# A change to a kernel

A Trainium2 kernel in raw Bass. Each change is traced through the code before it is run; then its result is given, and at the end why.

## The inputs

The reference program's inputs, by name, type and shape:

~~~text
x: float32 [16, 64, 256]
ctx_2048: float32 [16, 64, 256]
_lenS2: int32 [16]
mask_BxS2_bk0: bool [16, 64]
mask_BxS2_ik0: int32 [16, 64]
g_xattn: float32 [4]
g_ffn: float32 [4]
L0_xattn_w_q: float32 [256, 256]
L0_xattn_b_q: float32 [256]
L0_xattn_w_k: float32 [256, 256]
L0_xattn_b_k: float32 [256]
L0_xattn_w_v: float32 [256, 256]
L0_xattn_b_v: float32 [256]
L0_xattn_w_k_img: float32 [256, 256]
L0_xattn_b_k_img: float32 [256]
L0_xattn_w_v_img: float32 [256, 256]
L0_xattn_b_v_img: float32 [256]
L0_xattn_w_o: float32 [256, 256]
L0_xattn_b_o: float32 [256]
L0_xattn_g_q: float32 [256]
L0_xattn_g_k: float32 [256]
L0_xattn_g_k_img: float32 [256]
L0_ffn_A: float32 [8, 64, 256]
L0_ffn_B: float32 [8, 256, 64]
L0_ffn_Wr: float32 [8, 256]
L0_ffn_br: float32 [8]
L1_ffn_gate_w: float32 [16, 256]
L1_ffn_expert_gate_up: float32 [16, 352, 256]
L1_ffn_expert_down: float32 [16, 256, 176]
L1_ffn_shared_gate_up: float32 [1408, 256]
L1_ffn_shared_down: float32 [256, 704]
L1_ffn_shared_gate_vec: float32 [1, 256]
L2_xattn_Wq: float32 [256, 256]
L2_xattn_bq: float32 [256]
L2_xattn_Wk: float32 [256, 256]
L2_xattn_bk: float32 [256]
L2_xattn_Wv: float32 [256, 256]
L2_xattn_bv: float32 [256]
L2_xattn_Wo: float32 [256, 256]
L2_xattn_bo: float32 [256]
L2_xattn_ln_gamma: float32 [256]
L2_xattn_ln_beta: float32 [256]
L2_xattn_residual_scale: float32 []
L2_ffn_W1: float32 [1024, 256]
L2_ffn_W2: float32 [256, 1024]
L2_ffn_W3: float32 [1024, 256]
L3_xattn_Wq: float32 [256, 256]
L3_xattn_Wk: float32 [256, 256]
L3_xattn_Wv: float32 [256, 256]
L3_ffn_gate_w: float32 [32, 256]
L3_ffn_gate_bias: float32 [32]
L3_ffn_fc1_w: float32 [128, 256]
L3_ffn_fc2_w: float32 [256, 128]
L3_ffn_w1: float32 [32, 128, 128]
L3_ffn_w2: float32 [32, 128, 128]
L3_ffn_shared_up_w: float32 [512, 256]
L3_ffn_shared_down_w: float32 [256, 512]
~~~

## The kernel

This version passes the check below. Parts that the changes do not touch are left out, as marked.

~~~python
from contextlib import ExitStack, contextmanager
import numpy as np
import concourse.bass as bass
from concourse import mybir
# ... lines 5 to 10 stand in the diff
ACT = mybir.ActivationFunctionType
AX = mybir.AxisListType
P = 128
B, S, D = 16, 64, 256
TOK = B * S
NT = TOK // P
KC = D // P
BT = P // S
HALF = 512
# ... lines 20 to 26 left out
C1 = -(-(E1 * I1 + SI1) // P)
H2 = 1024
C2 = H2 // P
# ... lines 30 to 41 left out
def columns(pack):
    at, out = 0, {}
# ... lines 44 to 50 left out
W1COLS = KC * 2 * P + D
W2COLS = KC * 2 * P
W3COLS = P + LAT3
class Chain:
    def __init__(self, eng, sem):
        self.eng, self.sem, self.n, self.i, self.per = eng, sem, 0, None, 0
    def value(self):
        return self.n if self.i is None else self.i * self.per + self.n
    def link(self, ins):
        ins.then_inc(self.sem, 1)
        self.n += 1
        self.eng.wait_ge(self.sem, self.value())
    @contextmanager
    def loop(self, start, end, per):
        base = self.n
        with self.eng.Fori(start, end) as i:
# ... lines 67 to 70 left out
def flamingo_kernel(nc, x_in, ctx_in, ctxT_in, rows_in, early_in, late_in, w1_in, w2_in, w3_in,
                    mask1_in, mask2_in, identb_in, sel0_in, sel1_in, sel3_in, out):
    with ExitStack() as stack:
        def sb(name, shape, dt=F32):
# ... lines 75 to 91 stand in the diff
        wring = sb("wring", [P, 2, W1COLS])
# ... lines 93 to 99 stand in the diff
        sel0 = sb("sel0", [3 * E0, E0 * R0], BF16)
        sel1 = sb("sel1", [3 * EP1, C1 * P], BF16)
        sel3 = ctx[:, :, :].rearrange("p t n -> p (t n)").bitcast(BF16)[0:3 * E3, :]
        m8 = sb("m8", [P, NT, S], U8)
        m32 = kpair[:, 16 * NT * E3:18 * NT * E3].bitcast(I32).rearrange("p (t s) -> p t s", t=NT)
        mraw = sb("mraw", [P, B], I32)
        hi2 = sb("hi2", [P, B])
# ... lines 107 to 112 left out
        ss, ssv = (cr[:, n * NT * 32:(n + 1) * NT * 32].rearrange("p (t n) -> p t n", t=NT) for n in range(2))
# ... lines 114 to 127 left out
        g3 = kpair[:, SCR + 7 * NT * E3:SCR + 9 * NT * E3].bitcast(BF16)[:, 0:NT * 3 * E3]
        cm = sbuf_h[:, 0, :].bitcast(I32)
        ps = stack.enter_context(nc.psum_tensor("ps", [P, 8, 512], F32))
# ... lines 131 to 133 left out
        def L(name):
            a, n = LCOL[name]
            return late[:, a:a + n]
        def R(name):
            a, n = RCOL[name]
            return rows[:, a:a + n]
# ... lines 140 to 146 stand in the diff
        q16 = qT[:, :, :].rearrange("p c n -> p (c n)").bitcast(F16).rearrange("p (i c n) -> p i c n", i=2, c=KC)
        Vp = vpair[:, 0:B * 272].rearrange("p (b j h e) -> p b j h e", b=B, j=8, h=2)
        Vq = vpair[:, 0:B * 288].rearrange("p (b j h e) -> p b j h e", b=B, j=16, h=2)
        def tok(t):
# ... lines 151 to 184 stand in the diff
            sp.dma_start(ctxT[:, :, :], ctxT_in).then_inc(s_ctxT, 16)
            sp.dma_start(rows[:, :], rows_in.partition_broadcast(P)).then_inc(s_rows, 16)
            sp.dma_start(late[:, :], late_in).then_inc(s_late, 16)
            for dst, src in ((identb[:, :], identb_in), (sel0[:, :], sel0_in), (sel1[:, :], sel1_in),
# ... lines 189 to 207 stand in the diff
                sp.wait_ge(Fs[8]["resid"], t + 1)
                sp.dma_start(out[:, t, :], x[:, t, :]).then_inc(s_out, 16)
            sp.wait_ge(s_out, 16 * NT)
        @block.gpsimd
        def _(pool):
            ch = Chain(pool, s_pool)
            pool.dma_start(x[:, :, :], x_in).then_inc(s_x, 16)
            pool.memset(mhalf[:, :], -0.5).then_inc(s_cst, 1)
            def block_diagonal(v, e, first):
# ... lines 217 to 222 left out
                for h in range(2):
                    pool.memset(v[h * S:(h + 1) * S, :, :, h, e:e + 1].rearrange("p b j e -> p b (j e)"), 1.0).then_inc(
# ... lines 225 to 227 left out
            def rsqrt(out_ap, tmp, src, mul, eps, n, done):
                ch.link(pool.tensor_scalar(tmp, src, mul, eps, ALU.mult, ALU.add))
                pool.tensor_tensor(out_ap, tmp, mhalf[:, 0:n], ALU.pow).then_inc(done, 1)
# ... lines 231 to 233 left out
                    rsqrt(rstd[:, t:t + 1], ve[:, t:t + 1], mv[:, t, 1:2], 1.0, 1e-5, 1, ln_rstd)
            def rms_0(first):
                for q in range(2):
                    pool.wait_ge(A[0]["ss"], first + 4 * q + 4)
# ... lines 238 to 243 stand in the diff
                    if first + t >= 2:
                        pool.wait_ge(A[6]["sum"], first + t - 1)
                    pool.tensor_tensor(junk[:, t % 2, :], buf[:, t, :], buf[:, t, :], ALU.mult).then_inc(A[6]["sq"], 1)
            ln(0)
            rms_0(0)
            rms_0(NT)
            for l in range(1, NL):
                if l == 5:
                    for t in range(NT):
                        pool.wait_ge(A[4]["dvar"], t + 1)
                        rsqrt(rstd[:, t:t + 1], ve[:, t:t + 1], mv[:, t, 1:2], 1.0, 1e-5, 1, A[4]["drstd"])
                        if t >= 1:
                            pool.wait_ge(ln_var, NT * l + t)
                            rsqrt(rstd[:, t - 1:t], ve[:, t - 1:t], mv[:, t - 1, 1:2], 1.0, 1e-5, 1, ln_rstd)
# ... lines 258 to 268 stand in the diff
                        v = dst.rearrange("p (a two n) -> p a two n", two=2, n=n)
                        for k, op in enumerate((ALU.add, ALU.subtract)):
# ... lines 271 to 276 stand in the diff
        @block.tensor
        def _(pe):
            def mm(o, lhsT, rhs, start=True, stop=True):
                return pe.matmul(o, lhsT, rhs, start=start, stop=stop, skip_group_check=True)
            def rows_by_width(bank, actT, t, w):
                for k in range(KC):
                    ins = mm(ps[:, bank, 0:D], actT[:, k, tok(t)], w[:, k, :], k == 0, k == KC - 1)
                return ins
            def layernorm_T(l):
                for k in range(NT // 2):
# ... lines 287 to 291 left out
                    ins.then_inc(ln_Tfull, 1)
            def xT_ready(l, tiles):
                pe.wait_ge(ln_xT, (NT // 2) * l + (tiles + 1) // 2)
            def project(a, actT, w, first, l):
                for t in range(NT):
                    if first:
                        xT_ready(l, t + 1)
                    if t >= 4:
                        pe.wait_ge(a["raw"], first + t - 3)
# ... lines 301 to 399 left out
            def logits(l, w, e):
# ... lines 401 to 405 left out
            def up2(o, w, half):
                for k in range(KC):
                    ins = mm(o, w[:, k, :], xT[:, k, half * HALF:(half + 1) * HALF], k == 0, k == KC - 1)
                return ins
            def down_tokens(hid, half, w, first):
                for q in range(4):
                    t = 4 * half + q
                    ins = mm(ps[:, t // 2, (t % 2) * D:(t % 2 + 1) * D], hid[:, q * P:(q + 1) * P], w,
                             first and t % 2 == 0, True)
                return ins
# ... lines 416 to 418 left out
            def run_units(units, up, down):
                groups = units // 4
                def group(base, low, last, first):
                    for k in range(4):
                        if not (last and k == 3):
                            up(base + (k + 1), low + k + 1, (k + 1) % 4)
                        down(base + k, low + k, k, first and k < 2)
                up(0, 0, 0)
                group(0, 0, groups == 1, True)
                if groups > 2:
                    with pe.Fori(1, groups - 1) as i:
                        group(i * 4, 4, False, False)
                if groups > 1:
                    group(4 * (groups - 1), 4 * (groups - 1), True, False)
# ... lines 433 to 456 left out
            for t in range(NT):
# ... lines 458 to 463 left out
                if t % 4 == 3:
                    ins.then_inc(a2["sc_full"], 1)
            pe.wait_ge(a2["shift"], 2)
            for s in range(NT + 1):
                if s < NT:
                    pe.wait_ge(a2["p_ready"], 2 * (s // 4) + 2)
                    if s >= 2:
                        pe.wait_ge(a2["pT_ready"], s - 1)
                    pe.transpose(ps[:, 6 + s % 2, 0:P], probs[:, 0, tok(s)], ident).then_inc(a2["pT_full"], 1)
                t = s - 1
                if t >= 0:
                    pe.wait_ge(a2["pT_ready"], t + 1)
                    if t >= 2:
                        pe.wait_ge(a2["resid"], t - 1)
                    mm(ps[:, 4 + t % 2, 0:D], probs[:, 1, (t % 2) * P:(t % 2 + 1) * P], ctx[:, t, :]
                       ).then_inc(a2["pv_full"], 1)
# ... lines 480 to 495 stand in the diff
                else:
                    chunk = sel1[:, bass.ds((n - k) * (P // 2) + c * P, P)]
# ... lines 498 to 506 stand in the diff
                    for half in range(2):
                        for k in range(KC):
                            ins = mm(ps[:, 4 + 2 * c + half, :], w[:, k, c * P:(c + 1) * P],
# ... lines 510 to 520 stand in the diff
            pe.wait_ge(a["v_done"], B)
            projection_T(kc(L("wq2")), xT, 4)
            pe.wait_ge(a["q_ready"], 4)
            for s in range(NT + 2):
                t = s
                if t < NT:
                    pe.wait_ge(a["k_ready"], 8)
                    if t >= 1:
                        pe.wait_ge(a["sc_free"], t)
# ... lines 530 to 536 left out
                    ins.then_inc(a["sc_full"], 1)
                t = s - 2
                if t >= 0:
                    if t >= 2:
                        pe.wait_ge(a["resid"], t - 1)
                    out_T(a, t, 6 + t % 2)
                t = s - 1
                if 0 <= t < NT:
                    pe.wait_ge(a["p_ready"], t + 1)
                    if t >= 2:
                        pe.wait_ge(a["o_norm"], t - 1)
                    PT = probs[:, t % 2, 0:1024].rearrange("p (j c n) -> p j c n", j=4, c=KC)
                    pv(a, t, 4 + t % 2, lambda n, b: PT[:, n % 4, n // 4, b * S:(b + 1) * S], Vp, 8, 34)
                t = s - 2
                if t >= 0:
# ... lines 552 to 572 stand in the diff
            layernorm_T(6)
            project(a, xT, L("wq3"), NT, 6)
            transpose_normed(a, k_tok, 0)
            transpose_normed(a, q_tok, NT)
            pe.wait_ge(a["masked"], 2)
            pe.wait_ge(a["T_done"], 2 * NT)
            for s in range(NT + 1):
                t = s
                if t < NT:
                    for j in range(4):
                        if t >= 1:
                            pe.wait_ge(a["p_ready"], 4 * (t - 1) + j + 1)
                        g = slice(32 * j, 32 * j + 32)
                        for c in range(KC):
                            for u in range(2):
                                for b in range(BT):
                                    at = (2 * c + u) * P + b * S
# ... lines 590 to 593 left out
                        ins.then_inc(a["sc_full"], 1)
                t = s - 1
                if t >= 0:
                    pe.wait_ge(a["p_ready"], 4 * t + 4)
# ... lines 598 to 648 left out
        def _(act):
            def copy(o, i):
                return nc.scalar.activation(o, i, ACT.Copy)
            def layernorm_evac(l):
                for k in range(NT // 2):
                    act.wait_ge(ln_Tfull, (NT // 2) * l + k + 1)
                    copy(xT[:, :, 2 * k * P:2 * (k + 1) * P].rearrange("p c (t n) -> p t c n", t=2),
                         ps[:, k, :].rearrange("p (t c n) -> p t c n", t=2, c=KC)).then_inc(ln_xT, 1)
            def keys_masked(K, t, heads, mask, src):
                for h in range(heads):
                    ins = nc.scalar.activation(K[:, :, BT * t:BT * t + BT, h, :], src, ACT.Copy,
                                               scale=mask[:, h:h + 1])
# ... lines 661 to 698 left out
            for s in range(NT + 3):
                t = s
                if t < NT:
                    for j in range(4):
                        act.wait_ge(a["sc_free"], 4 * t + j + 1)
                        v = probs[:, t % 2, j * D:(j + 1) * D]
                        nc.scalar.activation(v, v, ACT.Exp, scale=0.25).then_inc(a["p_ready"], 1)
                t = s - 1
                if 0 <= t < NT:
                    act.wait_ge(a["pT_full"], 2 * t + 1)
                    if t >= 2:
                        act.wait_ge(a["pv_full"], t - 1)
                    copy(probs[:, t % 2, 1024:1536], ps[:, 4, :]).then_inc(a["pT_act"], 1)
# ... lines 712 to 714 left out
            def gates_evac(l, e):
                f = Fs[l]
                act.wait_ge(f["gT_full"], 1)
                copy(gT[0:3 * e, :], ps[:, 1, :].bitcast(BF16)[0:3 * e, :]).then_inc(f["gT_ready"], 1)
            def run_units(units, one):
                for k in range(4):
                    one(k, k, k)
                with act.Fori(1, units // 4) as i:
                    for k in range(4):
                        one(i * 4 + k, 4 + k, k)
            def unit(f, func, bank, o_free):
                def one(n, low, k):
                    act.wait_ge(f["up"], n + 1)
                    if low >= 2:
# ... lines 729 to 734 stand in the diff
            nc.scalar.activation(lb[:, 0:NT * E0], la[:, 0:NT * E0], ACT.Exp).then_inc(f["e"], 1)
            gates_evac(1, E0)
            for n in range(FF[1]):
                unit(f, ACT.Copy, lambda k: 4 + 2 * (k % 2), "h")(n, n, n)
            layernorm_evac(2)
            pd = probs[:, 0, 0:NT * P].rearrange("p (t n) -> p t n", t=NT)
            sv = cr[:, :].rearrange("p (t n) -> p t n", t=NT)
            for half in range(2):
                act.wait_ge(a2["shift"], half + 1)
                for b in range(BT):
                    r, ts = slice(b * S, (b + 1) * S), slice(4 * half, 4 * half + 4)
                    nc.scalar.activation(pd[r, ts, b * S:(b + 1) * S], sv[r, ts, :], ACT.Exp,
                                         scale=D ** -0.5).then_inc(a2["p_ready"], 1)
            for t in range(NT):
                act.wait_ge(a2["pT_full"], t + 1)
                if t >= 2:
                    act.wait_ge(a2["pv_full"], t - 1)
                copy(probs[:, 1, (t % 2) * P:(t % 2 + 1) * P], ps[:, 6 + t % 2, 0:P]).then_inc(a2["pT_ready"], 1)
            f = Fs[3]
            layernorm_evac(3)
            lg17 = lg[:, 0:NT * (E1 + 1)].rearrange("p (t e) -> p t e", t=NT)
            act.wait_ge(f["lread"], 1)
# ... lines 757 to 764 stand in the diff
                act.wait_ge(a["kq_done"], g + 1)
                src = sbuf_s[:, g % 2, :]
# ... lines 767 to 776 stand in the diff
                if t < NT:
                    act.wait_ge(a["sc_free"], t + 1)
                    v = probs[:, t % 2, 0:1024]
                    nc.scalar.activation(v, v, ACT.Exp, scale=0.25).then_inc(a["p_ready"], 1)
# ... lines 781 to 788 stand in the diff
            by_tokens(a, q_tok, NT)
            for t in range(2 * NT):
                act.wait_ge(a["T_full"], t + 1)
                copy((k16 if t < NT else q16)[:, 0, :, tok(t % NT)],
                     ps[:, 4 + t % 4, 0:D].rearrange("p (c n) -> p c n", c=KC)).then_inc(a["hi"], 1)
            for t in range(NT):
                for j in range(4):
                    act.wait_ge(a["sc_full"], 4 * t + j + 1)
                    if t >= 2:
                        act.wait_ge(a["pv_full"], t - 1)
                    nc.scalar.activation(probs[:, t % 2, j * 512:(j + 1) * 512], ps[:, j, :], ACT.Exp,
                                         scale=8 ** -0.5).then_inc(a["p_ready"], 1)
            f = Fs[7]
            layernorm_evac(7)
            act.wait_ge(f["logits"], 1)
            nc.scalar.activation(lb[:, :], ps[:, 0, 0:NT * E3], ACT.Exp, scale=-1.0).then_inc(f["e"], 1)
            for half in range(2):
                act.wait_ge(s_lat, half + 1)
                copy(qT[:, 0, half * HALF:(half + 1) * HALF], ps[:, 2 + half, :]).then_inc(s_latE, 1)
            gates_evac(7, E3)
            run_units(FF[7], unit(f, ACT.Relu, lambda k: 4 + 2 * (k % 2), "h"))
            act.wait_ge(f["down"], FF[7])
            for half in range(2):
                copy(qT[:, 1, half * HALF:(half + 1) * HALF], ps[:, half, :]).then_inc(s_yl, 1)
# ... lines 813 to 815 left out
        def _(v):
# ... lines 817 to 828 left out
                    v.tensor_tensor(buf[:, t, :], ps[:, 4 + t % 4, 0:D], bias, ALU.add).then_inc(a["raw"], 1)
# ... lines 830 to 856 left out
            def values(a, V, e, bias):
                for b in range(B):
                    v.wait_ge(a["v_full"], b + 1)
                    for h in range(2):
                        r = slice(h * S, (h + 1) * S)
                        src = ps[r, 4 + b % 4, 0:D // 2].rearrange("p (j e) -> p j e", e=e)
                        dst = V[r, b, :, h, 0:e]
# ... lines 864 to 870 left out
            def gate(l):
                return tg[:, (l // 2 if l % 2 == 0 else 4 + l // 2):][:, 0:1]
# ... lines 873 to 892 left out
            def residual(l, t, done, src, scalar):
                link(v.scalar_tensor_tensor(out=x[:, t, :], in0=src, scalar=scalar, in1=x[:, t, :], op0=ALU.mult,
                                            op1=ALU.add))
# ... lines 896 to 902 stand in the diff
                ln_stats(0, t)
                if t >= 2:
                    ln_norm(0, t - 2)
# ... lines 906 to 915 left out
            for s in range(NT + 4):
                t = s
                if t < NT:
                    for j in range(4):
                        v.wait_ge(a["sc_full"], 4 * t + j + 1)
                        if t >= 2 and j == 0:
                            v.wait_ge(a["pT_full"], 2 * (t - 1))
# ... lines 923 to 925 left out
                        v.tensor_tensor(probs[:, t % 2, j * D:(j + 1) * D].rearrange("p (h s) -> p h s", s=S), sc,
                                        mj.unsqueeze(2).to_broadcast([P, 4, S]), ALU.subtract).then_inc(a["sc_free"], 1)
# ... lines 928 to 930 left out
                    v.tensor_copy(probs[:, t % 2, 1536:2048], ps[:, 5, :]).then_inc(a["pT_dve"], 1)
                t = s - 2
                if 0 <= t < NT:
                    v.wait_ge(a["pv_full"], t + 1)
                    head_norm(a, t, 6, 16, 16, False).then_inc(a["o_norm"], 1)
                t = s - 3
                if 0 <= t < NT:
                    v.wait_ge(a["o_proj"], t + 1)
# ... lines 939 to 947 left out
            def split(g, e, f):
# ... lines 949 to 951 left out
                link(v.tensor_tensor(r1, g, gv[:, :, 0, :], ALU.subtract))
                link(v.tensor_copy(gv[:, :, 1, :], r1))
                link(v.tensor_tensor(r2, r1, gv[:, :, 1, :], ALU.subtract))
                v.tensor_copy(gv[:, :, 2, :], r2).then_inc(f["gates"], 1)
            def run_units(units, one):
                for k in range(4):
                    one(k, k, k)
# ... lines 959 to 969 stand in the diff
            v.wait_ge(f["logits"], 1)
            lgv, lav, lbv, lcv, ldv = (view(b_, E0) for b_ in (lg, la, lb, lc, ld))
            link(v.tensor_tensor(lgv, ps[:, 0, 0:NT * E0].rearrange("p (t e) -> p t e", t=NT),
                                 R("br0").unsqueeze(1).to_broadcast([P, NT, E0]), ALU.add))
            link(v.tensor_reduce(red[:, :], lgv, AX.X, ALU.max))
            v.tensor_tensor(lav, lgv, over(red[:, :], E0), ALU.subtract).then_inc(f["lread"], 1)
            v.wait_ge(f["lread"], 1)
# ... lines 977 to 986 left out
            def one_1(n, low, k):
                v.wait_ge(f["act"], n + 1)
                v.wait_ge(f["cw"], n + 1)
                if low >= 2:
                    v.wait_ge(f["down"], n - 1)
# ... lines 992 to 1022 left out
            f3 = Fs[3]
# ... lines 1024 to 1030 left out
            v.tensor_copy(lg17, ps[:, 0, 0:NT * (E1 + 1)].rearrange("p (t e) -> p t e", t=NT)).then_inc(f3["lread"], 1)
# ... lines 1032 to 1036 left out
            v.tensor_tensor(lbv, lg17[:, :, 0:E1], over(t8[:, :, 8 - TOP1], E1), ALU.subtract).then_inc(f3["lread"], 1)
# ... lines 1038 to 1042 left out
            v.wait_ge(f3["e"], 2)
# ... lines 1044 to 1050 left out
            split(ld24, EP1, f3)
            def one_3(n, low, k):
                v.wait_ge(f3["act"], n + 1)
                if low >= 1:
                    v.wait_ge(f3["h"], n)
                v.tensor_tensor(sbuf_t[:, k % 2, :], sbuf_s[:, k % 2, :], ps[:, 4 + (3 * k + 1) % 4, :],
                                ALU.mult).then_inc(f3["mid"], 1)
                v.wait_ge(f3["mid"], n + 1)
                v.wait_ge(f3["cw"], n + 1)
                if low >= 2:
# ... lines 1061 to 1066 stand in the diff
            bqk = L("bqk2")
            link(v.tensor_scalar(hi2[:, :], mraw[:, :], 0.5, 400.0, ALU.is_gt, ALU.mult))
            link(v.tensor_scalar(hi2[:, :], hi2[:, :], -200.0, None, ALU.add))
            link(v.tensor_scalar(rs[:, :], R("rs2"), 0.0, 0.3, ALU.max, ALU.min))
            for g in range(4):
                c = g // 2
                v.wait_ge(a["kq_full"], g + 1)
                if g >= 2:
                    v.wait_ge(a["k_ready"], 2 * (g - 1))
                dst = sbuf_s[:, g % 2, :]
                link(v.tensor_scalar(dst, ps[:, 4 + g, :], bqk[:, KC + c:KC + c + 1], None, ALU.add))
                clean(dst, HALF).then_inc(a["kq_done"], 1)
            values(a, Vp, 16, R("bv2"))
            v.wait_ge(a["v_done"], B)
            for at in range(0, B * 272, HALF):
                n = min(HALF, B * 272 - at)
                link(clean(vpair[:, at:at + n], n))
            for g in range(4):
                c, half = g // 2, g % 2
                v.wait_ge(a["kq_full"], 4 + g + 1)
# ... lines 1087 to 1092 stand in the diff
                    v.wait_ge(a["sc_full"], t + 1)
                    if t >= 2:
                        v.wait_ge(a["pv_full"], t - 1)
                    for b in range(BT):
                        ins = v.tensor_scalar(
                            probs[:, t % 2, 0:1024].rearrange("p (j c b n) -> p j c b n", j=4, c=KC, b=BT)[:, :, :, b, :],
                            ps[:, 0:4, 0:D].rearrange("p j (c b n) -> p j c b n", c=KC, b=BT)[:, :, :, b, :],
                            hi2[:, BT * t + b:BT * t + b + 1], -200.0, ALU.min, ALU.max)
                    ins.then_inc(a["sc_free"], 1)
                t = s - 1
                if 0 <= t < NT:
                    v.wait_ge(a["pv_full"], t + 1)
                    head_norm(a, t, 4 + t % 2, 16, 16, True).then_inc(a["o_norm"], 1)
                t = s - 2
                if 0 <= t < NT:
                    v.wait_ge(a["o_proj"], t + 1)
# ... lines 1109 to 1113 left out
                    v.bn_aggr(mv[:, t, :], st[:, t, :]).then_inc(a["dvar"], 1)
                t = s - 3
                if 0 <= t < NT:
                    d = junk[:, t % 2, :]
                    v.wait_ge(a["drstd"], t + 1)
                    link(v.tensor_scalar(d, d, mv[:, t, 0:1], rstd[:, t:t + 1], ALU.subtract, ALU.mult))
                    link(v.tensor_tensor(d, d, R("gamma2"), ALU.mult))
                    link(v.tensor_tensor(d, d, R("beta2"), ALU.add))
                    residual(4, t, a["resid"], d, gate(4))
# ... lines 1123 to 1128 stand in the diff
                if low >= 2:
# ... lines 1130 to 1135 stand in the diff
            v.wait_ge(s_vq, 2)
            sums_6(a, 0)
            values(a, Vq, 8, None)
            normalize_6(a, k_tok, 0)
            sums_6(a, NT)
            def remainders(first, dst):
                for t in range(NT):
                    v.wait_ge(a["hi"], first + t + 1)
                    v.tensor_tensor(dst[:, 1, :, tok(t)], ps[:, 4 + t % 4, 0:D].rearrange("p (c n) -> p c n", c=KC),
                                    dst[:, 0, :, tok(t)], ALU.subtract).then_inc(a["T_done"], 1)
            remainders(0, k16)
            normalize_6(a, q_tok, NT)
            v.wait_ge(a["T_done"], NT)
            for half in range(2):
# ... lines 1150 to 1155 left out
                ins.then_inc(a["masked"], 1)
            remainders(NT, q16)
            for t in range(NT + 1):
                if t < NT:
                    v.wait_ge(a["pv_full"], t + 1)
                    link(head_norm(a, t, 4 + t % 2, 32, 8, False))
                    v.sem_inc(a["o_norm"], 1)
# ... lines 1163 to 1230 left out
def kernel(**inputs):
# ... lines 1232 to 1246 left out
    rows_d = dict(bq0=a["L0_xattn_b_q"], bk0=a["L0_xattn_b_k_img"], bv0=even_odd(a["L0_xattn_b_v_img"], 16), bo0=a["L0_xattn_b_o"],
# ... lines 1248 to 1250 left out
                  gates=np.concatenate([a["g_xattn"], a["g_ffn"]]), first8=first8, lower4=lower4)
# ... lines 1252 to 1258 left out
    had = np.ones((1, 1), f)
    while had.shape[0] < P:
        had = np.block([[had, had], [had, -had]])
    kv3 = np.concatenate([a["L3_xattn_Wk"], a["L3_xattn_Wv"]])
    col = lambda b: b.reshape(KC, P).T
    late_d = dict(
# ... lines 1265 to 1268 left out
        had=had, w2f=wT(a["L2_ffn_W2"]), wk3=wT(kv3[0::2]), wq3=wT(a["L3_xattn_Wq"]), wv3=wT(even_odd(kv3[1::2].T, 8).T),
# ... lines 1270 to 1285 left out
    def selector(expert_of, e):
        one = (expert_of[None, :] == np.arange(e)[:, None])
# ... lines 1288 to 1305 left out
~~~

## The check

Each version is built for the chip and then run in the instruction-level simulator with its race detector on. The run must end, and the outputs must be finite and agree with the reference within bounds. A version can fail by a data race, a semaphore race, a deadlock, NaN or inf, wrong values, a read of memory that it has not written, or a refusal by the build. The simulator fills memory that was never written with NaN and refuses most reads of bytes that still belong to an earlier tile.

## Change 1, to the kernel above

~~~diff
--- before.py
+++ after.py
@@ -5,6 +5,7 @@
 F32 = mybir.dt.float32
 BF16 = mybir.dt.bfloat16
 F16 = mybir.dt.float16
+F32R = mybir.dt.float32r
 I32 = mybir.dt.int32
 U8 = mybir.dt.uint8
 ALU = mybir.AluOpType
@@ -75,17 +76,21 @@
             return stack.enter_context(nc.sbuf_tensor(name, shape, dt))
         def sem(name):
             return stack.enter_context(nc.semaphore(name))
+        def sb_twice(name, shape):
+            with nc.sbuf_tensor(name, shape, F32) as full:
+                pass
+            return full, sb(name + "_r", shape, F32R)
         x = sb("x", [P, NT, D])
-        xn = sb("xn", [P, NT, D])
+        xn, xn_r = sb_twice("xn", [P, NT, D])
         xT = sb("xT", [P, KC, TOK])
         ctx = sb("ctx", [P, NT, D])
         ctxT = sb("ctxT", [P, KC, TOK])
-        qT = sb("qT", [P, KC, TOK])
+        qT, qT_r = sb_twice("qT", [P, KC, TOK])
         k_tok = qT[:, :, :].rearrange("p c (t n) -> p (c t) n", n=D)
         q_tok = xn
-        kpair = sb("kpair", [P, KC * B * 4 * S])
+        kpair, kpair_r = sb_twice("kpair", [P, KC * B * 4 * S])
         vpair = sb("vpair", [P, B * 288])
-        probs = sb("probs", [P, 2, 2048])
+        probs, probs_r = sb_twice("probs", [P, 2, 2048])
         rows = sb("rows", [P, RN])
         early = sb("early", [P, EN])
         late = sb("late", [P, LN_])
@@ -93,7 +98,7 @@
         sbuf_s = sb("act_s", [P, 2, HALF])
         sbuf_t = sb("mid_t", [P, 2, HALF])
         junk, oN = sbuf_t[:, 0, :].rearrange("p (a n) -> p a n", a=2), sbuf_t[:, 1, :].rearrange("p (a n) -> p a n", a=2)
-        sbuf_h = sb("hid_h", [P, 2, HALF])
+        sbuf_h, hid_r = sb_twice("hid_h", [P, 2, HALF])
         oT = sbuf_h[:, 1, :].rearrange("p (a n) -> p a n", a=2)
         gT = sb("gT", [3 * E3, TOK], BF16)
         identb = sb("identb", [P, P], BF16)
@@ -140,7 +145,17 @@
         def kc(ap):
             return ap.rearrange("p (k n) -> p k n", k=KC)
         ident = E("ident")
-        w2h = probs[:, 0, :]
+        w2h = kpair[:, 0:C2 * D]
+        s3 = probs_r[:, :, :].rearrange("p a n -> p (a n)")
+        s5 = kpair_r[:, 4096:8192]
+        W_ = W1COLS
+        WH, WL, HH = ({l: r[:, a:b].rearrange("p (c n) -> p c n", c=2) for l, r in ((3, s3), (5, s5))}
+                      for a, b in ((0, 2 * W_), (2 * W_, 4 * W_), (4 * W_, 4 * W_ + 2 * HALF)))
+        HL = hid_r
+        XH = qT_r
+        XL = {3: xn_r[:, :, :].rearrange("p t n -> p (t n)").rearrange("p (c n) -> p c n", c=KC),
+              5: kpair_r[:, 0:KC * TOK].rearrange("p (c n) -> p c n", c=KC)}
+        yT = qT
         Kp = kpair[:, 0:KC * B * 2 * S].rearrange("p (c b h s) -> p c b h s", c=KC, b=B, h=2)
         Kq = kpair[:, :].bitcast(F16).rearrange("p (i c b m s) -> p i c b m s", i=2, c=KC, b=B, m=4)
         k16 = probs[:, 1, :].bitcast(F16).rearrange("p (i c n) -> p i c n", i=2, c=KC)
@@ -151,34 +166,31 @@
             return slice(t * P, (t + 1) * P)
         s_x, s_ctxT, s_early, s_rows, s_late, s_misc, s_out = map(sem, (
             "x_landed", "ctxT_landed", "early_landed", "rows_landed", "late_landed", "misc_landed", "out_stored"))
-        s_dve, s_pool, s_act = sem("dve_chain"), sem("pool_chain"), sem("act_chain")
+        s_dve, s_pool = sem("dve_chain"), sem("pool_chain")
         s_cst = sem("consts_ready")
         s_tanh = sem("tanh_ready")
         ln_var, ln_rstd, ln_xn, ln_Tfull, ln_xT = map(sem, (
             "ln_variance", "ln_rstd", "ln_normed", "ln_transposed", "ln_xT"))
         w2_bf, w2_mm, w2_ev = sem("w2_butterfly"), sem("w2_hadamard"), sem("w2_ready")
-        A = {}
-        for l in (0, 4, 6):
-            A[l] = {n: sem(f"a{l}_{n}") for n in (
-                ["v_full", "v_done", "q_ready", "k_ready", "sc_full", "sc_free", "p_ready", "pv_full", "o_norm",
-                 "oT_full", "oT_ready", "o_proj", "resid"]
-                + (["pr_full", "raw", "ss", "rms", "normed", "T_full", "T_done"] if l != 4 else
-                   ["kq_full", "kq_done"])
-                + (["pT_full", "pT_act", "pT_dve"] if l == 0 else [])
-                + (["sq", "sum", "hi", "masked"] if l == 6 else []) + (["dvar", "drstd"] if l == 4 else []))}
-        a2 = {n: sem(f"a2_{n}") for n in ("sc_full", "shift", "p_ready", "pT_full", "pT_ready", "pv_full", "resid")}
-        Fs = {}
-        for l in (1, 3, 5, 7, 8):
-            Fs[l] = {n: sem(f"f{l}_{n}") for n in (
-                ["up", "act", "h", "down", "resid"]
-                + (["cw"] if l in (1, 3, 7) else []) + (["mid"] if l in (3, 7) else [])
-                + (["logits", "e", "gates", "gT_full", "gT_ready", "lread"] if l in (1, 3, 7) else [])
-                + (["land0", "land1"] if l in (3, 5, 7) else []))}
+        class Named(dict):
+            def __init__(self, prefix):
+                super().__init__()
+                self.prefix = prefix
+            def __missing__(self, name):
+                self[name] = sem(self.prefix + name)
+                return self[name]
+        A = {l: Named(f"attention{l}_") for l in (0, 4, 6)}
+        a2 = Named("attention2_")
+        Fs = {l: Named(f"ffn{l}_") for l in (1, 3, 5, 7, 8)}
         s_lat, s_latE, s_yl = sem("lat_full"), sem("lat_ready"), sem("y_ready")
         s_vq = sem("vq_cleared")
         s_sel3 = sem("sel3_landed")
         block = stack.enter_context(nc.Block())
         FF = {1: 8, 3: 2 * C1, 5: 2 * C2, 7: 2 * E3, 8: 2 * C3S}
+        def down_weights(l, i, c):
+            if l == 3:
+                return wring[:, c, W2COLS:W1COLS]
+            return L("w2f")[:, (slice(c * D, (c + 1) * D) if isinstance(i, int) else bass.ds(i * (2 * D) + c * D, D))]
         @block.sync
         def _(sp):
             sp.dma_start(early[:, :], early_in).then_inc(s_early, 16)
@@ -189,19 +201,24 @@
                              (m8[:, :, :], mask1_in), (mraw[:, :], mask2_in),
                              (ctx[:, :, :], ctx_in)):
                 sp.dma_start(dst, src).then_inc(s_misc, 16)
-            before = None
             for l, w, cols, chunks in ((3, w1_in, W1COLS, C1), (5, w2_in, W2COLS, C2), (7, w3_in, W3COLS, E3)):
                 f = Fs[l]
-                if before is not None:
-                    sp.wait_ge(Fs[before]["down"], FF[before])
+                if l > 3:
+                    before = Fs[l - 2]
+                    sp.wait_ge(before["up_lo"], C1 if l == 5 else C2)
                     if l == 5:
+                        sp.wait_ge(before["down_lo"], C1)
                         sp.dma_start(sel3, sel3_in).then_inc(s_sel3, 16)
-                before = l
                 for c in range(2):
                     sp.dma_start(wring[:, c, 0:cols], w[c]).then_inc(f[f"land{c}"], 16)
                 with sp.Fori(1, chunks // 2) as i:
                     for c in range(2):
-                        sp.wait_ge(f["down"], i * 4 + (2 * c - 2))
+                        if l == 7:
+                            sp.wait_ge(f["down"], i * 4 + (2 * c - 2))
+                        else:
+                            sp.wait_ge(f["up_lo"], i * 2 + (c - 1))
+                        if l == 3:
+                            sp.wait_ge(f["down_lo"], i * 2 + (c - 1))
                         sp.dma_start(wring[:, c, 0:cols], w[bass.ds(i * 2 + c, 1)].rearrange("o p n -> (o p) n")
                                      ).then_inc(f[f"land{c}"], 16)
             for t in range(NT):
@@ -238,6 +255,24 @@
                     r = slice(4 * q, 4 * q + 4)
                     rsqrt(ssr[:, first // NT, r], ssv[:, first // NT, r], ss[:, first // NT, r], 1.0 / D, 1e-6, 4,
                           A[0]["rms"])
+            def split_weights(l, chunks, first=True, others=True):
+                f = Fs[l]
+                def one(c, at, down):
+                    pool.wait_ge(f["up_hi"], at + 1)
+                    pool.tensor_tensor(WL[l][:, c, 0:W2COLS], wring[:, c, 0:W2COLS], WH[l][:, c, 0:W2COLS],
+                                       ALU.subtract).then_inc(f["up_lo"], 1)
+                    pool.wait_ge(f["up_lo"], at + 1)
+                    pool.wait_ge(f["down_hi"], at + 1)
+                    pool.tensor_tensor(WL[l][:, c, W2COLS:W1COLS], down, WH[l][:, c, W2COLS:W1COLS],
+                                       ALU.subtract).then_inc(f["down_lo"], 1)
+                    pool.wait_ge(f["down_lo"], at + 1)
+                if first:
+                    for c in range(2):
+                        one(c, c, down_weights(l, 0, c))
+                if others:
+                    with pool.Fori(1, chunks // 2) as i:
+                        for c in range(2):
+                            one(c, i * 2 + c, down_weights(l, i, c))
             def squares_6(buf, first):
                 for t in range(NT):
                     pool.wait_ge(A[6]["raw"], first + t + 1)
@@ -258,11 +293,15 @@
                     pool.wait_ge(ln_var, NT * l + NT)
                     rsqrt(rstd[:, NT - 1:NT], ve[:, NT - 1:NT], mv[:, NT - 1, 1:2], 1.0, 1e-5, 1, ln_rstd)
                     block_diagonal(Vq, 8, False)
+                    split_weights(5, C2, first=False)
                 else:
                     ln(l)
-                if l == 3:
+                if l == 4:
+                    split_weights(5, C2, others=False)
+                if l == 1:
                     pool.wait_ge(s_late, 16)
-                    src, dst = L("w2f"), w2h[:, :]
+                    pool.wait_ge(A[0]["sc_full"], 4 * NT)
+                    src, dst = L("w2f"), w2h
                     for stage in range(3):
                         n = (1 << stage) * D
                         u = src.rearrange("p (a two n) -> p a two n", two=2, n=n)
@@ -271,6 +310,14 @@
                             pool.tensor_tensor(v[:, :, k, :], u[:, :, 0, :], u[:, :, 1, :], op).then_inc(w2_bf, 1)
                         pool.wait_ge(w2_bf, 2 * stage + 2)
                         src, dst = dst, src
+                if l == 3:
+                    for k in range(4):
+                        pool.wait_ge(Fs[3]["x_hi"], k + 1)
+                        q = slice(k * D, (k + 1) * D)
+                        pool.tensor_tensor(XL[3][:, :, q], xT[:, :, q], XH[:, :, q], ALU.subtract).then_inc(
+                            Fs[3]["x_lo"], 1)
+                        pool.wait_ge(Fs[3]["x_lo"], k + 1)
+                    split_weights(3, C1)
                 if l == 6:
                     squares_6(k_tok, 0)
                     squares_6(q_tok, NT)
@@ -480,16 +527,46 @@
             f3 = Fs[3]
             layernorm_T(3)
             logits(3, kc(L("gate1")), E1 + 1)
+            pe.wait_ge(w2_bf, 6)
+            for n in range(4):
+                mm(ps[:, 4 + n, :], L("had"), w2h[:, n * 512:(n + 1) * 512]).then_inc(w2_mm, 1)
             gates_T(3, EP1)
-            ring1 = [wring[:, c, 0:KC * 2 * P].rearrange("p (k g n) -> p k g n", k=KC, g=2) for c in range(2)]
+            def chunk_of(n, k):
+                return n // 2 if isinstance(n, int) else n // 2
+            def gate_up(l, o, c, g, half):
+                w = [W[l][:, c, 0:W2COLS].rearrange("p (k g n) -> p k g n", k=KC, g=2)[:, :, g, :] for W in (WH, WL)]
+                for n, (wi, xs) in enumerate(((w[1], XH), (w[0], XL[l]), (w[0], XH))):
+                    for k in range(KC):
+                        ins = mm(o, wi[:, k, :], xs[:, k, half * HALF:(half + 1) * HALF], n == 0 and k == 0,
+                                 n == 2 and k == KC - 1)
+                return ins
+            def down_T(l, n, k, first):
+                f, c, half = Fs[l], k // 2, k % 2
+                pe.wait_ge(f["h_lo"], n + 1)
+                if half == 0:
+                    pe.wait_ge(f["down_lo"], chunk_of(n, k) + 1)
+                for d in range(KC):
+                    w = [W[l][:, c, W2COLS + d * P:W2COLS + (d + 1) * P] for W in (WH, WL)]
+                    for m, (wi, hs) in enumerate(((w[1], HH[l]), (w[0], HL), (w[0], HH[l]))):
+                        ins = mm(ps[:, 2 * half + d, :], wi, hs[:, half, :], first and m == 0, m == 2)
+                ins.then_inc(f["down"], 1)
+            def back_to_tokens(l):
+                for t in range(NT):
+                    if t % 4 == 0:
+                        pe.wait_ge(Fs[l]["yT"], 2 * (t // 4) + 2)
+                    for d in range(KC):
+                        ins = pe.transpose(ps[:, t // 2, (t % 2) * D + d * P:(t % 2) * D + (d + 1) * P],
+                                           yT[:, d, tok(t)], ident)
+                    if t % 2:
+                        ins.then_inc(Fs[l]["y"], 1)
             def up_3(n, low, k):
                 c, half = k // 2, k % 2
                 if half == 0:
-                    pe.wait_ge(f3[f"land{c}"], (n - k) * 4 + 16)
+                    pe.wait_ge(f3["up_lo"], chunk_of(n, k) + 1)
                 at_least(f3["h"], n - 1, low - 1)
-                up2(ps[:, 4 + (3 * k) % 4, :], ring1[c][:, :, 0, :], half)
+                gate_up(3, ps[:, 4 + (3 * k) % 4, :], c, 0, half)
                 at_least(f3["act"], n, low)
-                up2(ps[:, 4 + (3 * k + 1) % 4, :], ring1[c][:, :, 1, :], half).then_inc(f3["up"], 1)
+                gate_up(3, ps[:, 4 + (3 * k + 1) % 4, :], c, 1, half).then_inc(f3["up"], 1)
                 at_least(f3["mid"], n, low)
                 if isinstance(n, int):
                     chunk = sel1[:, (n // 2) * P:(n // 2 + 1) * P]
@@ -498,9 +575,11 @@
                 mm(ps[:, 4 + (3 * k + 2) % 4, :], chunk, gT[0:3 * EP1, half * HALF:(half + 1) * HALF]
                    ).then_inc(f3["cw"], 1)
             def down_3(n, low, k, first):
-                pe.wait_ge(f3["h"], n + 1)
-                down_tokens(sbuf_h[:, k % 2, :], k % 2, wring[:, k // 2, KC * 2 * P:W1COLS], first).then_inc(f3["down"], 1)
+                down_T(3, n, k, first)
+            pe.wait_ge(f3["x_lo"], 4)
+            pe.wait_ge(w2_ev, 4)
             run_units(FF[3], up_3, down_3)
+            back_to_tokens(3)
             a = A[4]
             def projection_T(w, actT, n0):
                 for c in range(KC):
@@ -510,11 +589,7 @@
                                      actT[:, k, half * HALF:(half + 1) * HALF], k == 0, k == KC - 1)
                         ins.then_inc(a["kq_full"], 1)
             projection_T(kc(L("wk2")), ctxT, 0)
-            pe.wait_ge(w2_bf, 6)
-            for n in range(4):
-                pe.wait_ge(a["kq_done"], n + 1)
-                mm(ps[:, 4 + n, :], L("had"), w2h[:, n * 512:(n + 1) * 512]).then_inc(w2_mm, 1)
-            pe.wait_ge(w2_ev, 4)
+            pe.wait_ge(a["kq_done"], 4)
             values(a, L("wv2"))
             layernorm_T(4)
             xT_ready(4, NT)
@@ -552,21 +627,19 @@
                     out_projection(a, t, 6 + t % 2, L("wo2"))
             f5 = Fs[5]
             layernorm_T(5)
-            xT_ready(5, NT)
-            ring2 = [wring[:, c, 0:W2COLS].rearrange("p (k g n) -> p k g n", k=KC, g=2) for c in range(2)]
+            pe.wait_ge(f5["x_lo"], 4)
             def up_5(n, low, k):
                 c, half = k // 2, k % 2
                 if half == 0:
-                    pe.wait_ge(f5[f"land{c}"], (n - k) * 4 + 16)
+                    pe.wait_ge(f5["up_lo"], chunk_of(n, k) + 1)
                 at_least(f5["act"], n - 1, low - 1)
-                up2(ps[:, 4 + 2 * (k % 2), :], ring2[c][:, :, 0, :], half)
+                gate_up(5, ps[:, 4 + 2 * (k % 2), :], c, 0, half)
                 at_least(f5["h"], n - 1, low - 1)
-                up2(ps[:, 5 + 2 * (k % 2), :], ring2[c][:, :, 1, :], half).then_inc(f5["up"], 1)
+                gate_up(5, ps[:, 5 + 2 * (k % 2), :], c, 1, half).then_inc(f5["up"], 1)
             def down_5(n, low, k, first):
-                pe.wait_ge(f5["h"], n + 1)
-                at = (n // 2) * D if isinstance(n, int) else (n - k) * (D // 2) + (k // 2) * D
-                down_tokens(sbuf_h[:, k % 2, :], k % 2, L("w2f")[:, bass.ds(at, D)], first).then_inc(f5["down"], 1)
+                down_T(5, n, k, first)
             run_units(FF[5], up_5, down_5)
+            back_to_tokens(5)
             a = A[6]
             project(a, ctxT, L("wk3"), 0, 6)
             values(a, L("wv3"))
@@ -729,6 +802,40 @@
                         act.wait_ge(f[o_free], n - 1)
                     nc.scalar.activation(sbuf_s[:, k % 2, :], ps[:, bank(k), :], func).then_inc(f["act"], 1)
                 return one
+            def up_hi(l, c, slot):
+                act.wait_ge(Fs[l][f"land{slot}"], (c - slot) * 8 + 16)
+                copy(WH[l][:, slot, 0:W2COLS], wring[:, slot, 0:W2COLS]).then_inc(Fs[l]["up_hi"], 1)
+            def down_hi(l, i, slot):
+                copy(WH[l][:, slot, W2COLS:W1COLS], down_weights(l, i, slot)).then_inc(Fs[l]["down_hi"], 1)
+            def run_split_units(l, units, bank):
+                f = Fs[l]
+                def group(i, first, last):
+                    for k in range(4):
+                        n = i * 4 + k
+                        act.wait_ge(f["up"], n + 1)
+                        if not (first and k < 2):
+                            act.wait_ge(f["h"], n - 1)
+                        nc.scalar.activation(sbuf_s[:, k % 2, :], ps[:, bank(k), :], ACT.Silu).then_inc(f["act"], 1)
+                        if k == 0 and not first:
+                            up_hi(l, i * 2 + 1, 1)
+                        if k == 2 and not last:
+                            up_hi(l, i * 2 + 2, 0)
+                        if k == 1 and not first:
+                            act.wait_ge(f["down"], n - 1)
+                            down_hi(l, i, 1)
+                        if k == 3 and not last:
+                            act.wait_ge(f["down"], n - 1)
+                            down_hi(l, i + 1, 0)
+                        act.wait_ge(f["h"], n + 1)
+                        copy(HH[l][:, k % 2, :], sbuf_h[:, k % 2, :]).then_inc(f["h_hi"], 1)
+                group(0, True, False)
+                with act.Fori(1, units // 4 - 1) as i:
+                    group(i, False, False)
+                group(units // 4 - 1, False, True)
+                for half in range(2):
+                    act.wait_ge(f["down"], units - 1 + half)
+                    for d in range(KC):
+                        copy(yT[:, d, half * HALF:(half + 1) * HALF], ps[:, 2 * half + d, :]).then_inc(f["yT"], 1)
             f = Fs[1]
             layernorm_evac(1)
             act.wait_ge(f["lread"], 1)
@@ -757,8 +864,18 @@
             nc.scalar.activation(rk[:, 0:NT], lg17[:, :, E1], ACT.Exp, scale=-1.0).then_inc(f["e"], 1)
             act.wait_ge(f["lread"], 2)
             nc.scalar.activation(lb[:, 0:NT * E1], lb[:, 0:NT * E1], ACT.Exp).then_inc(f["e"], 1)
+            for k in range(4):
+                q = slice(k * D, (k + 1) * D)
+                copy(XH[:, :, q], xT[:, :, q]).then_inc(f["x_hi"], 1)
+            for c in range(2):
+                up_hi(3, c, c)
+                down_hi(3, 0, c)
+            for n in range(4):
+                act.wait_ge(w2_mm, n + 1)
+                nc.scalar.activation(L("w2f")[:, n * 512:(n + 1) * 512], ps[:, 4 + n, :], ACT.Copy,
+                                     scale=1.0 / 32).then_inc(w2_ev, 1)
             gates_evac(3, EP1)
-            run_units(FF[3], unit(f, ACT.Silu, lambda k: 4 + (3 * k) % 4, "h"))
+            run_split_units(3, FF[3], lambda k: 4 + (3 * k) % 4)
             a = A[4]
             for g in range(4):
                 c, half = g // 2, g % 2
@@ -767,10 +884,9 @@
                 for h in range(2):
                     nc.scalar.activation(Kp[:, c, half * 8:half * 8 + 8, h, :], src.rearrange("p (b s) -> p b s", s=S),
                                          ACT.Copy, scale=E("pair")[:, h:h + 1]).then_inc(a["k_ready"], 1)
-            for n in range(4):
-                act.wait_ge(w2_mm, n + 1)
-                nc.scalar.activation(L("w2f")[:, n * 512:(n + 1) * 512], ps[:, 4 + n, :], ACT.Copy,
-                                     scale=1.0 / 32).then_inc(w2_ev, 1)
+            for c in range(2):
+                up_hi(5, c, c)
+                down_hi(5, 0, c)
             layernorm_evac(4)
             for s in range(NT + 2):
                 t = s
@@ -781,8 +897,13 @@
                 t = s - 2
                 if t >= 0:
                     out_T_evac(a, t, 6 + t % 2)
-            layernorm_evac(5)
-            run_units(FF[5], unit(Fs[5], ACT.Silu, lambda k: 4 + 2 * (k % 2), "h"))
+            for k in range(4):
+                act.wait_ge(ln_Tfull, (NT // 2) * 5 + k + 1)
+                copy(XH[:, :, 2 * k * P:2 * (k + 1) * P].rearrange("p c (t n) -> p t c n", t=2),
+                     ps[:, k, :].rearrange("p (t c n) -> p t c n", t=2, c=KC)).then_inc(Fs[5]["x_hi"], 1)
+                act.wait_ge(Fs[5]["x_hi"], k + 1)
+                act.sem_inc(ln_xT, 1)
+            run_split_units(5, FF[5], lambda k: 4 + 2 * (k % 2))
             a = A[6]
             by_tokens(a, k_tok, 0)
             layernorm_evac(6)
@@ -896,7 +1017,8 @@
                 if l + 1 < NL:
                     link(v.bn_stats(st[:, t, :], x[:, t, :]))
                     v.bn_aggr(mv[:, t, :], st[:, t, :]).then_inc(ln_var, 1)
-                v.sem_inc(done, 1)
+                if done is not None:
+                    v.sem_inc(done, 1)
             a = A[0]
             v.wait_ge(s_x, 16)
             for t in range(NT):
@@ -959,11 +1081,18 @@
                 with v.Fori(1, units // 4) as i:
                     for k in range(4):
                         one(i * 4 + k, 4 + k, k)
+            def remainder(l, n, k):
+                v.wait_ge(Fs[l]["h_hi"], n + 1)
+                v.tensor_tensor(HL[:, k % 2, :], sbuf_h[:, k % 2, :], HH[l][:, k % 2, :], ALU.subtract).then_inc(
+                    Fs[l]["h_lo"], 1)
             def ffn_residual(l, f, units):
                 for t in range(NT + 1):
                     if t < NT:
-                        v.wait_ge(f["down"], units - 1 + t // 4)
-                        residual(l, t, f["resid"], ps[:, t // 2, (t % 2) * D:(t % 2 + 1) * D], gate(l))
+                        if l in (3, 5):
+                            v.wait_ge(f["y"], t // 2 + 1)
+                        else:
+                            v.wait_ge(f["down"], units - 1 + t // 4)
+                        residual(l, t, None, ps[:, t // 2, (t % 2) * D:(t % 2 + 1) * D], gate(l))
                     if t >= 1:
                         ln_norm(l + 1, t - 1)
             f = Fs[1]
@@ -1061,6 +1190,7 @@
                     v.wait_ge(f3["down"], n - 1)
                 v.tensor_tensor(sbuf_h[:, k % 2, :], sbuf_t[:, k % 2, :], ps[:, 4 + (3 * k + 2) % 4, :],
                                 ALU.mult).then_inc(f3["h"], 1)
+                remainder(3, n, k)
             run_units(FF[3], one_3)
             ffn_residual(3, f3, FF[3])
             a = A[4]
@@ -1087,6 +1217,12 @@
                 dst = qT[:, c, half * HALF:(half + 1) * HALF]
                 link(v.tensor_scalar(dst, ps[:, 4 + g, :], bqk[:, c:c + 1], None, ALU.add))
                 clean(dst, HALF).then_inc(a["q_ready"], 1)
+            def x_lo_5(k):
+                v.wait_ge(Fs[5]["x_hi"], k + 1)
+                v.tensor_tensor(XL[5][:, :, 2 * k * P:2 * (k + 1) * P].rearrange("p c (t n) -> p t c n", t=2),
+                                ps[:, k, :].rearrange("p (t c n) -> p t c n", t=2, c=KC),
+                                XH[:, :, 2 * k * P:2 * (k + 1) * P].rearrange("p c (t n) -> p t c n", t=2),
+                                ALU.subtract).then_inc(Fs[5]["x_lo"], 1)
             for s in range(NT + 4):
                 t = s
                 if t < NT:
@@ -1123,6 +1259,9 @@
                 t = s - 4
                 if 0 <= t:
                     ln_norm(5, t)
+                if t in (3, 5, 7):
+                    x_lo_5((t - 3) // 2)
+            x_lo_5(3)
             f5 = Fs[5]
             def one_5(n, low, k):
                 v.wait_ge(f5["act"], n + 1)
@@ -1130,6 +1269,7 @@
                     v.wait_ge(f5["down"], n - 1)
                 v.tensor_tensor(sbuf_h[:, k % 2, :], sbuf_s[:, k % 2, :], ps[:, 5 + 2 * (k % 2), :],
                                 ALU.mult).then_inc(f5["h"], 1)
+                remainder(5, n, k)
             run_units(FF[5], one_5)
             ffn_residual(5, f5, FF[5])
             a = A[6]
~~~

### Trace

1. Hunks in order.
- F32R is added.
- `sb_twice` gives two names over the same bytes for xn, qT, kpair, probs and hid_h.
- `w2h` moves to kpair[0:2048]. WH/WL/HH take 4096 columns of probs (l=3) or kpair 4096:8192 (l=5). XH and `yT` are qT, and XL is xn or kpair[0:2048].
- Semaphores are made on first use.
- SP ring waits become `up_lo`/`down_lo`.
- Pool gains `split_weights` and `x_lo` for l=3; the butterfly moves to l=1.
- PE gets the Hadamard matmuls earlier, three-term `gate_up`/`down_T`, and `back_to_tokens`.
- ACT gets `run_split_units`, the copies to WH/HH/XH, and `x_hi` for layer 5 in place of `layernorm_evac(5)`.
- DVE gets `remainder`, `y` waits, and `x_lo_5` inside and after the layer-4 loop.

2. Sizes. W1COLS = 2·2·128+256 = 768. WH is 0:1536, WL is 1536:3072, HH is 3072:4096. probs has 2·2048 = 4096 columns. kpair has 2·16·4·64 = 8192, so `kpair_r[:, 4096:8192]` fits exactly.

3. Are the ring reuses covered? For l=3, i=1, c=0, SP waits `up_lo` ≥ 1 and `down_lo` ≥ 1. Pool's chunk 0 subtractions read wring after `up_hi`/`down_hi`, so ACT's reads are complete too, and PE no longer reads wring here. The ACT land wait `(c - slot) * 8 + 16` gives 16 for chunk 0 and 32 for chunk 2 in slot 0. For l=5, SP waits for all C1 counts. This reuse is ordered.

4. WH overwrites. In group i, k=0, n=4i, ACT has `up` ≥ 4i+1, so units 4i-2 and 4i-1 have finished with slot 1 and `up_hi(l, i * 2 + 1, 1)` is safe. At k=2, `up` ≥ 4i+3 frees slot 0. For down weights, k=1 waits `down` ≥ 4i and k=3 waits `down` ≥ 4i+2, which are the last readers of each slot. Increment order is chunks 0, 1, 2, 3, … as Pool expects.

5. Can the split FFN lock up? PE does up(4i) before down(4i-1), and needs `up_lo` ≥ 2i+1. ACT issues that `up_hi` in group i-1 at k=2, after up of unit 4i-2, with no need of down(4i-1). Pool's preceding `down_hi` came at k=1 after `down` ≥ 4i-4. No cycle appears here. `remainder` waits `h_hi` ≥ n+1, which ACT gives after `h` ≥ n+1.

6. HL is the same memory as sbuf_h. `remainder` subtracts elementwise in place after ACT's copy (`h_hi`). DVE's next write to that half waits `down` ≥ n-1, after PE's reads. This holds.

7. Down banks. half 0 uses banks 0,1 and half 1 uses banks 2,3. Units 0 and 1 start each bank with `first and m == 0`. ACT reads banks 0,1 at `down` ≥ units-1, after the last half-0 unit, and the skill's PSUM page allows concurrent use of different banks. `back_to_tokens` writes banks 0,1 only after `yT` ≥ 2 and banks 2,3 after 4. DVE waits `y` ≥ t//2+1, one bank per count. XH is dead when yT is written, since PE's matmuls complete in program order (the skill's TensorE page).

8. Hadamard move. Pool waits layer 0's `sc_full` ≥ 32 before writing kpair[0:2048]. Three stages end in w2h. PE waits `w2_bf` ≥ 6. Banks 4-7 from layer 2 were drained before LN 3 could complete. `SCR` and the scratch views in kpair stand in omitted lines, so no claim is made about their overlap.

9. Layer 4 to layer 5 on DVE. The loop is `for s in range(NT + 4)` with NT = 1024/128 = 8. Its tail is `t = s - 4`, then `if t in (3, 5, 7): x_lo_5((t - 3) // 2)`. Trips s=0..6 give t=-4..2 and no call. At s=7, t=3 and `x_lo_5(0)` runs, whose first line is `v.wait_ge(Fs[5]["x_hi"], k + 1)`, thus `x_hi` ≥ 1. Can ACT supply it while DVE stands at s=7?

10. The only layer-5 `x_hi` increments are in ACT's `for k in range(4)` after its layer-4 loop. They first wait `ln_Tfull` ≥ 4·5+1 = 21. That count comes from PE's `layernorm_T(5)`, which follows PE's whole layer-4 loop, `for s in range(NT + 2)`.

11. Can PE finish that loop? At PE s=9, t = s-2 = 7 and `pe.wait_ge(a["resid"], t - 1)` needs resid ≥ 6. DVE calls `residual(4, t, a["resid"], ...)` at t = s-3, once per trip: s=3 gives 1, and s=7 gives t=4 and count 5. The sixth comes from s=8. DVE is still in s=7. So PE sits at resid ≥ 6 with 5, DVE at `x_hi` ≥ 1 with 0, and ACT cannot reach `x_hi` because `ln_Tfull` ≥ 21 is not reached.

12. Does another path break this ring? `head_norm` for t=7, counted in `o_norm`, also stands at DVE s=8, so it is no help. The extra `x_lo_5(3)` after the loop suggests call k was meant to lag one pair, but every transpose of LN 5 is placed after PE's loop, so all three in-loop calls come too early for it. The first already closes the cycle. DVE's queue does not move later instructions over the wait: ScalarE and VectorE queues are strict FIFO in the skill's PSUM page.

13. Remaining places. XL[5] overwrites Kp only after `x_hi`, hence after all scores. `ln_xT` is incremented after `x_hi` is observed. Pool's `split_weights(5, others=False)` needs ACT's `up_hi(5)`, issued before `layernorm_evac(4)`, so it completes.

14. Weighing. The rings in layers 3 and 5 close their hazards. The wait cycle at DVE s=7 is independent of timing and falls before layer 5 starts. No certain earlier fault is visible; the unseen kpair scratch offsets and the builder's acceptance of the float32r views are the remaining doubt. The forecast is a deadlock among DVE, PE and ACT at the end of layer 4.

Verdict before the run: it deadlocks (chance of passing: 3 in 100).

### Result

The version deadlocked.

~~~text
DeadlockException: Deadlock detected!
simulate(): machine quiescent with 31 timeline(s) still parked — deadlock:
  core 0 I-2410: parked on SemWait { wait: SyncWait { sync_type: semaphore, id: 211, ant_name: Some("attention4_resid"), wait_mode: sem_ge_imm, wait_value: Some(6), wait_reg: None }, receive_overhead_ns: 12 }
  core 0 I-471: parked on SemWait { wait: SyncWait { sync_type: semaphore, id: 145, ant_name: Some("attention4_dvar"), wait_mode: sem_ge_imm, wait_value: Some(7), wait_reg: None }, receive_overhead_ns: 35 }
  core 0 I-4745: parked on SemWait { wait: SyncWait { sync_type: semaphore, id: 208, ant_name: Some("attention4_oT_full"), wait_mode: sem_ge_imm, wait_value: Some(8), wait_reg: None }, receive_overhead_ns: 8 }
[cut]
~~~

## Trying a fix

Steps 9 to 12 found this. The cut message shows PE awaiting `attention4_resid` 6, as step 11 counts; Pool awaiting `attention4_dvar` 7, due at DVE s=8; and ACT awaiting `attention4_oT_full` 8. All four `x_lo_5` calls must follow DVE's loop.

~~~diff
--- before.py
+++ after.py
@@ -1260,7 +1260,6 @@
                 if 0 <= t:
                     ln_norm(5, t)
-                if t in (3, 5, 7):
-                    x_lo_5((t - 3) // 2)
-            x_lo_5(3)
+            for k in range(4):
+                x_lo_5(k)
             f5 = Fs[5]
             def one_5(n, low, k):
~~~

DVE now finishes every `resid` increment and `ln_norm(5, t)` before awaiting `x_hi`, so PE can leave layer 4 and run `layernorm_T(5)`. The count of `x_lo` stays four, and banks 0 to 3 stay untouched until PE sees it. Layers 5 to 8 have not yet run: the split ring of layer 5, its overlap with `kpair` scratch, and the output bounds could hide a second fault. Layer 3 already ran the same ring, which favours a pass. Chance of passing: 82 in 100.

The patched version passed the check.

The pass confirms that the cycle was the only fault the check meets; the patched version was not run on a chip. It cures the fault with more order than needed. "All four `x_lo_5` calls must follow" is false: only call 0, at s=7, had to move (read from the code, not run; the inner waits of `layernorm_T` stand in left-out lines). The overlap of call 1 with the loop is given up. "stay untouched" holds only from the moment PE's transposes of LN 5 have filled banks 0 to 3.

## Why change 1 failed

The rule comes from the code: each engine's stream meets its waits in order, so DVE must give every count that PE needs to leave its layer-4 loop before it waits for anything that follows that loop. Before the change DVE's loop held no wait for the transposes of LN 5, which PE issues after its own loop: ACT alone emptied the banks, in `layernorm_evac(5)`. The Trainium skill's page on hangs names unsatisfiable semaphore waits as a cause, so a chip would hang too (not run).

The trace in hindsight. Steps 9 to 11 decided it. Step 12 is false in "all three in-loop calls come too early": one call does. The call at s=9 follows DVE's wait for `o_proj` on t=7, which PE issues in its last loop trip, and needs tiles 0 to 3, normalised by s=7. The call at s=11 needs tiles 4 and 5, normalised by s=9. Step 8 left the scratch offsets in `kpair` open and step 14 the float32r views; the deadlock shows that the build accepted those views, and the patched version's pass covers the scratch overlap in the simulator.

To carry over. When a wait for another engine's later stage is put inside a software-pipelined loop, check at that trip whether the producer can leave its own loop with the counts this engine has given so far.
